# Re-timing of the mamba stages beside the expert stages, with the state scan and the routing each split into smaller stages

A Trainium2 kernel in raw Bass, reviewed for correctness before it was run.

## The reference

~~~python
import numpy as np
import jax
import jax.numpy as jnp
def _softmax(x, axis=-1):
    return jax.nn.softmax(x, axis=axis)
def _gelu(x):
    return jax.nn.gelu(x, approximate=True)
def _silu(x):
    return jax.nn.silu(x)
def _sigmoid(x):
    return jax.nn.sigmoid(x)
def _layernorm(x, axis=-1, eps=1e-05):
    m = jnp.mean(x, axis=axis, keepdims=True)
    v = jnp.var(x, axis=axis, keepdims=True)
    return (x - m) / jnp.sqrt(v + eps)
def _scatter_add(tgt, idx, src, axis=0):
    return tgt.at[idx].add(src)
def _segment_sum(src, seg, n):
    return jax.ops.segment_sum(src, seg, n)
kernel_name = 'mk_early_fusion_d1_tok_img1024_r4_c33859'
def setup_inputs(seed: int=0):
    np.random.seed(seed)
    _w = jnp.asarray
    def _rec_inputs():
        import jax
        import jax.numpy as jnp
        _rk = jax.random.key(seed)
        x = 7.22013e-05 + 1.00017 * jax.random.normal(jax.random.fold_in(_rk, 1), (8, 64, 256, 4), jnp.float32)
        txt = -1.32754e-10 + 0.999995 * jax.random.normal(jax.random.fold_in(_rk, 2), (8, 128, 256), jnp.float32)
        return (x, txt)
    x, txt = _rec_inputs()
    def _L0_tok_setup():
        import jax, jax.numpy as jnp
        import numpy as np
        B, F, L, H, D = (8, 64, 256, 4, 64)
        MODEL = H * F
        WIN = 128
        def _local_mask():
            m = np.ones((L, L), dtype=bool)
            m = np.tril(m, WIN - 1)
            m = np.triu(m, -(WIN - 1))
            return jnp.asarray(m)
        def _flatten(y):
            n = y.shape[0]
            return y.transpose(0, 2, 3, 1).reshape(n, L, -1)
        key = jax.random.key(seed)
        ks = jax.random.split(key, 12)
        s = lambda n: 1.0 / np.sqrt(n)
        xav = np.sqrt(6.0 / (L + L))
        return {'x': jax.random.normal(ks[0], (B, F, L, H), jnp.float32), 'Wq_w': jax.random.normal(ks[1], (D, F), jnp.float32) * s(F), 'Wq_b': jnp.zeros((D,), jnp.float32), 'Wk_w': jax.random.normal(ks[2], (D, F), jnp.float32) * s(F), 'Wk_b': jnp.zeros((D,), jnp.float32), 'Wv_w': jax.random.normal(ks[3], (D, F), jnp.float32) * s(F), 'Wv_b': jnp.zeros((D,), jnp.float32), 'w_bias': jax.random.uniform(ks[4], (L, L), jnp.float32, -xav, xav), 'out_w': jax.random.normal(ks[5], (H * D, MODEL), jnp.float32) * s(H * D), 'out_b': jnp.zeros((MODEL,), jnp.float32), 'ln_g': jnp.ones((MODEL,), jnp.float32), 'ln_b': jnp.zeros((MODEL,), jnp.float32), 'local_mask': _local_mask()}
    _L0_tok_all = _L0_tok_setup()
    _L0_tok_in = {k: v for k, v in _L0_tok_all.items() if k in ('Wq_w', 'Wq_b', 'Wk_w', 'Wk_b', 'Wv_w', 'Wv_b', 'w_bias', 'out_w', 'out_b', 'ln_g', 'ln_b', 'local_mask')}
    del _L0_tok_all
    def _L0_attn_setup():
        import jax, jax.numpy as jnp
        import numpy as np
        B_, L_, D_MODEL = (4, 512, 256)
        EXPAND, D_STATE, D_CONV = (2, 16, 4)
        D_IN = EXPAND * D_MODEL
        DT_RANK = D_MODEL // 16
        LN_EPS = 1e-05
        def _mamba(x, W_in, conv_w, conv_b, W_x, W_dt, b_dt, A_log, D):
            Bb, L, _ = x.shape
            xz = x @ W_in
            x_in, z = (xz[..., :D_IN], xz[..., D_IN:])
            xp = jnp.pad(x_in, ((0, 0), (D_CONV - 1, 0), (0, 0)))
            xc = conv_b
            for k in range(D_CONV):
                xc = xc + xp[:, k:k + L, :] * conv_w[:, k]
            xc = jax.nn.silu(xc)
            dbc = xc @ W_x
            dt = dbc[..., :DT_RANK]
            Bm = dbc[..., DT_RANK:DT_RANK + D_STATE]
            Cm = dbc[..., DT_RANK + D_STATE:]
            delta = jax.nn.softplus(dt @ W_dt + b_dt)
            A = -jnp.exp(A_log)
            u_t = jnp.swapaxes(xc, 0, 1)
            d_t = jnp.swapaxes(delta, 0, 1)
            B_t = jnp.swapaxes(Bm, 0, 1)
            C_t = jnp.swapaxes(Cm, 0, 1)
            def step(h, inp):
                u, d, b, c = inp
                dA = jnp.exp(d[..., None] * A)
                h = h * dA + (d * u)[..., None] * b[:, None, :]
                y = jnp.einsum('bds,bs->bd', h, c)
                return (h, y)
            h0 = jnp.zeros((Bb, D_IN, D_STATE), dtype=x.dtype)
            _, ys = jax.lax.scan(step, h0, (u_t, d_t, B_t, C_t))
            y = jnp.swapaxes(ys, 0, 1) + xc * D
            y = y * jax.nn.silu(z)
            return y @ (W_in[:0, :0] if False else None) if False else y
        key = jax.random.key(seed)
        ks = jax.random.split(key, 8)
        s = 0.02
        x = jax.random.normal(ks[0], (B_, L_, D_MODEL), dtype=jnp.float32)
        W_in = jax.random.normal(ks[1], (D_MODEL, 2 * D_IN), dtype=jnp.float32) * s
        conv_w = jax.random.normal(ks[2], (D_IN, D_CONV), dtype=jnp.float32) * 0.1
        conv_b = jnp.zeros((D_IN,), dtype=jnp.float32)
        W_x = jax.random.normal(ks[3], (D_IN, DT_RANK + 2 * D_STATE), dtype=jnp.float32) * s
        W_dt = jax.random.normal(ks[4], (DT_RANK, D_IN), dtype=jnp.float32) * s
        b_dt = jnp.log(jnp.expm1(jnp.full((D_IN,), 0.01, dtype=jnp.float32)))
        A_log = jnp.log(jnp.broadcast_to(jnp.arange(1, D_STATE + 1, dtype=jnp.float32), (D_IN, D_STATE)))
        Dp = jnp.ones((D_IN,), dtype=jnp.float32)
        W_out = jax.random.normal(ks[5], (D_IN, D_MODEL), dtype=jnp.float32) * s
        gamma = jnp.ones((D_MODEL,), dtype=jnp.float32)
        beta = jnp.zeros((D_MODEL,), dtype=jnp.float32)
        return dict(x=x, W_in=W_in, conv_w=conv_w, conv_b=conv_b, W_x=W_x, W_dt=W_dt, b_dt=b_dt, A_log=A_log, D=Dp, W_out=W_out, gamma=gamma, beta=beta)
    _L0_attn_all = _L0_attn_setup()
    _L0_attn_in = {k: v for k, v in _L0_attn_all.items() if k in ('W_in', 'conv_w', 'conv_b', 'W_x', 'W_dt', 'b_dt', 'A_log', 'D', 'W_out', 'gamma', 'beta')}
    del _L0_attn_all
    def _L0_ffn_setup():
        import jax, jax.numpy as jnp
        import numpy as np
        LOOPS = 2
        NUM_GROUPS = 4
        EXPERTS_PER_GROUP = 2
        NUM_EXPERTS = NUM_GROUPS * EXPERTS_PER_GROUP
        GROUPS_TOP_K = 2
        TOP_K = 1
        RMS_EPS = 1e-06
        EPS = 1e-09
        def _rmsnorm(x, w):
            return x * jax.lax.rsqrt(jnp.mean(x * x, axis=-1, keepdims=True) + RMS_EPS) * w
        def _combine_weights(x_flat, w_macro, w_micro):
            T = x_flat.shape[0]
            macro = jax.nn.softmax(x_flat @ w_macro.T, axis=-1)
            mvals, midx = jax.lax.top_k(macro, GROUPS_TOP_K)
            mvals = mvals / (jnp.sum(mvals, axis=-1, keepdims=True) + EPS)
            micro = jax.nn.softmax(jnp.einsum('td,ged->tge', x_flat, w_micro), axis=-1)
            uvals, uidx = jax.lax.top_k(micro, TOP_K)
            uvals = uvals / (jnp.sum(uvals, axis=-1, keepdims=True) + EPS)
            tok = jnp.arange(T)
            combine = jnp.zeros((T, NUM_EXPERTS), x_flat.dtype)
            for s in range(GROUPS_TOP_K):
                g = midx[:, s]
                wg = mvals[:, s:s + 1]
                li = uidx[tok, g]
                lv = uvals[tok, g]
                eidx = g[:, None] * EXPERTS_PER_GROUP + li
                combine = combine.at[tok[:, None], eidx].add(lv * wg)
            return combine
        key = jax.random.key(seed)
        ks = jax.random.split(key, 6)
        B, S, D, F = (2, 256, 256, 512)
        return {'z': jax.random.normal(ks[0], (B, S, D), jnp.float32), 'norm_w': jnp.ones((D,), jnp.float32), 'w_macro': jax.random.normal(ks[1], (NUM_GROUPS, D), jnp.float32) * D ** (-0.5), 'w_micro': jax.random.normal(ks[2], (NUM_GROUPS, EXPERTS_PER_GROUP, D), jnp.float32) * D ** (-0.5), 'w1': jax.random.normal(ks[3], (NUM_EXPERTS, F, D), jnp.float32) * D ** (-0.5), 'w2': jax.random.normal(ks[4], (NUM_EXPERTS, D, F), jnp.float32) * F ** (-0.5)}
    _L0_ffn_all = _L0_ffn_setup()
    _L0_ffn_in = {k: v for k, v in _L0_ffn_all.items() if k in ('norm_w', 'w_macro', 'w_micro', 'w1', 'w2')}
    del _L0_ffn_all
    return {'x': x, 'txt': txt, 'L0_tok_Wq_w': _L0_tok_in['Wq_w'], 'L0_tok_Wq_b': _L0_tok_in['Wq_b'], 'L0_tok_Wk_w': _L0_tok_in['Wk_w'], 'L0_tok_Wk_b': _L0_tok_in['Wk_b'], 'L0_tok_Wv_w': _L0_tok_in['Wv_w'], 'L0_tok_Wv_b': _L0_tok_in['Wv_b'], 'L0_tok_w_bias': _L0_tok_in['w_bias'], 'L0_tok_out_w': _L0_tok_in['out_w'], 'L0_tok_out_b': _L0_tok_in['out_b'], 'L0_tok_ln_g': _L0_tok_in['ln_g'], 'L0_tok_ln_b': _L0_tok_in['ln_b'], 'L0_tok_local_mask': _L0_tok_in['local_mask'], 'L0_attn_W_in': _L0_attn_in['W_in'], 'L0_attn_conv_w': _L0_attn_in['conv_w'], 'L0_attn_conv_b': _L0_attn_in['conv_b'], 'L0_attn_W_x': _L0_attn_in['W_x'], 'L0_attn_W_dt': _L0_attn_in['W_dt'], 'L0_attn_b_dt': _L0_attn_in['b_dt'], 'L0_attn_A_log': _L0_attn_in['A_log'], 'L0_attn_D': _L0_attn_in['D'], 'L0_attn_W_out': _L0_attn_in['W_out'], 'L0_attn_gamma': _L0_attn_in['gamma'], 'L0_attn_beta': _L0_attn_in['beta'], 'L0_ffn_norm_w': _L0_ffn_in['norm_w'], 'L0_ffn_w_macro': _L0_ffn_in['w_macro'], 'L0_ffn_w_micro': _L0_ffn_in['w_micro'], 'L0_ffn_w1': _L0_ffn_in['w1'], 'L0_ffn_w2': _L0_ffn_in['w2']}
def reference(x, txt, L0_tok_Wq_w, L0_tok_Wq_b, L0_tok_Wk_w, L0_tok_Wk_b, L0_tok_Wv_w, L0_tok_Wv_b, L0_tok_w_bias, L0_tok_out_w, L0_tok_out_b, L0_tok_ln_g, L0_tok_ln_b, L0_tok_local_mask, L0_attn_W_in, L0_attn_conv_w, L0_attn_conv_b, L0_attn_W_x, L0_attn_W_dt, L0_attn_b_dt, L0_attn_A_log, L0_attn_D, L0_attn_W_out, L0_attn_gamma, L0_attn_beta, L0_ffn_norm_w, L0_ffn_w_macro, L0_ffn_w_micro, L0_ffn_w1, L0_ffn_w2):
    import jax
    import jax.numpy as jnp
    def _L0_tok_ref(x, Wq_w, Wq_b, Wk_w, Wk_b, Wv_w, Wv_b, w_bias, out_w, out_b, ln_g, ln_b, local_mask):
        import jax, jax.numpy as jnp
        import numpy as np
        B, F, L, H, D = (8, 64, 256, 4, 64)
        MODEL = H * F
        WIN = 128
        def _local_mask():
            m = np.ones((L, L), dtype=bool)
            m = np.tril(m, WIN - 1)
            m = np.triu(m, -(WIN - 1))
            return jnp.asarray(m)
        def _flatten(y):
            n = y.shape[0]
            return y.transpose(0, 2, 3, 1).reshape(n, L, -1)
        def proj(w, b):
            y = jnp.einsum('nclh,dc->ndlh', x, w) + b[None, :, None, None]
            return _flatten(y)
        q = proj(Wq_w, Wq_b)
        k = proj(Wk_w, Wk_b)
        v = proj(Wv_w, Wv_b)
        wb = w_bias * local_mask.astype(w_bias.dtype)
        ew = jnp.exp(wb)
        ek = jnp.exp(k)
        num = jnp.einsum('ts,nsd->ntd', ew, ek * v)
        den = jnp.einsum('ts,nsd->ntd', ew, ek)
        y = jax.nn.sigmoid(q) * num / den
        h = y @ out_w + out_b + _flatten(x)
        mu = jnp.mean(h, axis=-1, keepdims=True)
        var = jnp.mean(jnp.square(h - mu), axis=-1, keepdims=True)
        return (h - mu) * jax.lax.rsqrt(var + 1e-05) * ln_g + ln_b
    def _L0_attn_ref(x, W_in, conv_w, conv_b, W_x, W_dt, b_dt, A_log, D, W_out, gamma, beta):
        import jax, jax.numpy as jnp
        import numpy as np
        B_, L_, D_MODEL = (4, 512, 256)
        EXPAND, D_STATE, D_CONV = (2, 16, 4)
        D_IN = EXPAND * D_MODEL
        DT_RANK = D_MODEL // 16
        LN_EPS = 1e-05
        def _mamba(x, W_in, conv_w, conv_b, W_x, W_dt, b_dt, A_log, D):
            Bb, L, _ = x.shape
            xz = x @ W_in
            x_in, z = (xz[..., :D_IN], xz[..., D_IN:])
            xp = jnp.pad(x_in, ((0, 0), (D_CONV - 1, 0), (0, 0)))
            xc = conv_b
            for k in range(D_CONV):
                xc = xc + xp[:, k:k + L, :] * conv_w[:, k]
            xc = jax.nn.silu(xc)
            dbc = xc @ W_x
            dt = dbc[..., :DT_RANK]
            Bm = dbc[..., DT_RANK:DT_RANK + D_STATE]
            Cm = dbc[..., DT_RANK + D_STATE:]
            delta = jax.nn.softplus(dt @ W_dt + b_dt)
            A = -jnp.exp(A_log)
            u_t = jnp.swapaxes(xc, 0, 1)
            d_t = jnp.swapaxes(delta, 0, 1)
            B_t = jnp.swapaxes(Bm, 0, 1)
            C_t = jnp.swapaxes(Cm, 0, 1)
            def step(h, inp):
                u, d, b, c = inp
                dA = jnp.exp(d[..., None] * A)
                h = h * dA + (d * u)[..., None] * b[:, None, :]
                y = jnp.einsum('bds,bs->bd', h, c)
                return (h, y)
            h0 = jnp.zeros((Bb, D_IN, D_STATE), dtype=x.dtype)
            _, ys = jax.lax.scan(step, h0, (u_t, d_t, B_t, C_t))
            y = jnp.swapaxes(ys, 0, 1) + xc * D
            y = y * jax.nn.silu(z)
            return y @ (W_in[:0, :0] if False else None) if False else y
        y = _mamba(x, W_in, conv_w, conv_b, W_x, W_dt, b_dt, A_log, D) @ W_out
        h = x + y
        mu = jnp.mean(h, axis=-1, keepdims=True)
        var = jnp.mean(jnp.square(h - mu), axis=-1, keepdims=True)
        return (h - mu) / jnp.sqrt(var + LN_EPS) * gamma + beta
    def _L0_ffn_ref(z, norm_w, w_macro, w_micro, w1, w2):
        import jax, jax.numpy as jnp
        import numpy as np
        LOOPS = 2
        NUM_GROUPS = 4
        EXPERTS_PER_GROUP = 2
        NUM_EXPERTS = NUM_GROUPS * EXPERTS_PER_GROUP
        GROUPS_TOP_K = 2
        TOP_K = 1
        RMS_EPS = 1e-06
        EPS = 1e-09
        def _rmsnorm(x, w):
            return x * jax.lax.rsqrt(jnp.mean(x * x, axis=-1, keepdims=True) + RMS_EPS) * w
        def _combine_weights(x_flat, w_macro, w_micro):
            T = x_flat.shape[0]
            macro = jax.nn.softmax(x_flat @ w_macro.T, axis=-1)
            mvals, midx = jax.lax.top_k(macro, GROUPS_TOP_K)
            mvals = mvals / (jnp.sum(mvals, axis=-1, keepdims=True) + EPS)
            micro = jax.nn.softmax(jnp.einsum('td,ged->tge', x_flat, w_micro), axis=-1)
            uvals, uidx = jax.lax.top_k(micro, TOP_K)
            uvals = uvals / (jnp.sum(uvals, axis=-1, keepdims=True) + EPS)
            tok = jnp.arange(T)
            combine = jnp.zeros((T, NUM_EXPERTS), x_flat.dtype)
            for s in range(GROUPS_TOP_K):
                g = midx[:, s]
                wg = mvals[:, s:s + 1]
                li = uidx[tok, g]
                lv = uvals[tok, g]
                eidx = g[:, None] * EXPERTS_PER_GROUP + li
                combine = combine.at[tok[:, None], eidx].add(lv * wg)
            return combine
        B, S, D = z.shape
        T = B * S
        for _ in range(LOOPS):
            zn = _rmsnorm(z, norm_w)
            x = zn.reshape(T, D)
            combine = _combine_weights(x, w_macro, w_micro)
            h = jax.nn.silu(jnp.einsum('td,efd->tef', x, w1))
            y = jnp.einsum('tef,edf->ted', h, w2)
            mixed = jnp.einsum('ted,te->td', y, combine)
            z = z + mixed.reshape(B, S, D)
        return z
    h = _L0_tok_ref(x, L0_tok_Wq_w, L0_tok_Wq_b, L0_tok_Wk_w, L0_tok_Wk_b, L0_tok_Wv_w, L0_tok_Wv_b, L0_tok_w_bias, L0_tok_out_w, L0_tok_out_b, L0_tok_ln_g, L0_tok_ln_b, L0_tok_local_mask)
    h = jnp.concatenate([h, txt], axis=1)
    h = h + _L0_attn_ref(_layernorm(h, axis=-1), L0_attn_W_in, L0_attn_conv_w, L0_attn_conv_b, L0_attn_W_x, L0_attn_W_dt, L0_attn_b_dt, L0_attn_A_log, L0_attn_D, L0_attn_W_out, L0_attn_gamma, L0_attn_beta)
    h = h + _L0_ffn_ref(_layernorm(h, axis=-1), L0_ffn_norm_w, L0_ffn_w_macro, L0_ffn_w_micro, L0_ffn_w1, L0_ffn_w2)
    return h
_drawn_inputs = setup_inputs
def setup_inputs(seed=0):
    import zlib
    import numpy as np
    out = dict(_drawn_inputs(seed))
    spreads = {'L0_tok_Wq_b': (0.0, 0.667),
     'L0_tok_Wk_b': (0.0, 0.8),
     'L0_tok_Wv_b': (0.0, 0.1),
     'L0_tok_out_b': (0.0, 0.1),
     'L0_tok_ln_g': (1.0, 0.2),
     'L0_tok_ln_b': (0.0, 0.1),
     'L0_attn_conv_b': (0.0, 0.8),
     'L0_attn_b_dt': (-4.600166320800781, 0.6),
     'L0_attn_D': (1.0, 0.6),
     'L0_attn_gamma': (1.0, 0.2),
     'L0_attn_beta': (0.0, 0.1),
     'L0_ffn_norm_w': (1.0, 0.2)}
    factors = {'L0_tok_w_bias': 5.629,
     'L0_attn_W_in': 5.334,
     'L0_attn_conv_w': 7.982,
     'L0_attn_W_x': 8.0,
     'L0_attn_W_dt': 8.0,
     'L0_attn_A_log': 8.0,
     'L0_attn_W_out': 6.027}
    for name, (base, spread) in spreads.items():
        noise = np.random.default_rng([zlib.crc32(name.encode()), seed]).standard_normal(out[name].shape)
        drawn = base * np.exp(spread * noise) if base else spread * noise
        out[name] = jnp.asarray(drawn.astype(out[name].dtype))
    for name, factor in factors.items():
        out[name] = (out[name] * factor).astype(out[name].dtype)
    return out
~~~

## The kernel before

This version passed the check below.

Parts that the change does not touch are left out, as marked.

~~~python
from contextlib import ExitStack
import concourse.bass as bass
from concourse import mybir
F32 = mybir.dt.float32
BF16 = mybir.dt.bfloat16
F16 = mybir.dt.float16
I32 = mybir.dt.int32
ACT = mybir.ActivationFunctionType
ALU = mybir.AluOpType
AX = mybir.AxisListType.X
P = 128
B, F, L, H = 8, 64, 256, 4
LT = 128
D = H * F
T = L + LT
TB = T // P
LB = L // P
KB = D // P
DIN = 2 * D
M = DIN // P
S = 16
R = D // 16
TAPS = 4
G, EPG = 4, 2
E = G * EPG
FF = 512
FB = FF // P
LOOPS = 2
NX = LOOPS * E
LOG = G + E
W_TOP = 2.0 ** 14
LN_EPS, RMS_EPS, TOP_EPS = 1e-5, 1e-6, 1e-9
ROWS = ("out_b", "ln_g", "ln_b", "gamma", "beta")
C_CONV, C_CONVB, C_BDT, C_D, C_A = 0, TAPS, TAPS + 1, TAPS + 2, TAPS + 3
CH = TAPS + 3 + S
BESIDE = [
    (0, "project", 0), (0, "project", 1), (2, "mix", 0), (5, "turn_mixed", 0), (6, "mix_out", 0),
    (12, "turn_x2", 0), (13, "widen_x", 0), (13, "widen_x", 1), (13, "widen_x", 2), (13, "widen_x", 3),
    (13, "u", 0), (13, "u", 1), (14, "u", 2), (15, "u", 3), (16, "states_in", 0), (17, "delta", 0),
    (18, "widen_z", 0), (20, "ln", 0),
] + [(20 + 2 * k, "scan", k) for k in range(S)] + [(57, "mamba_out", 0), (62, "route", 0), (62, "logits", 0)]
def schedule(mamba, experts):
    beside = [(at, name, k) for at, name, k in BESIDE if mamba]
    steps = [("load", 0)] if mamba else []
    if not experts:
        order = [(name, k) for _, name, k in beside]
        at = order.index(("mix", 0))
        for e in range(E):
            order.insert(at, ("w1_max", e))
            at += 1 + e % 2
        order.insert(order.index(("turn_x2", 0)), ("w1_scale", 0))
        at = order.index(("turn_x2", 0)) + 1
        for e in range(E):
            order.insert(at, ("w1_split", e))
            at += 2
        steps += order
    else:
        units = []
        for n in range(1, NX + 1):
            ups = [("up", n, 0), ("up", n, 1)] if n < NX else []
            downs = [("down", n - 1, 0), ("down", n - 1, 1)]
            if n == E:
                units += downs + [("route", 1)] + ups[:1] + [("logits", 1)] + ups[1:] + [("weigh", 1)]
            else:
                for j in range(2):
                    units += ups[j:j + 1] + downs[j:j + 1]
        units.append(("store", 0))
        done = 0
        for unit in units:
            while beside and beside[0][0] <= done:
                steps.append(beside.pop(0)[1:])
            steps.append(unit)
            done += unit[0] in ("up", "down")
        steps += [one[1:] for one in beside]
    steps = [one if len(one) == 2 else (one[0], one[1:]) for one in steps]
    if mamba:
        steps += [("up", (NX, 0)), ("up", (NX, 1)), ("weigh", 0), ("handover", 0)]
    placed = []
    for name, k in steps:
        placed.append((name, k))
        if name == "scan" and k:
            placed.append(("sum_y", k - 1))
    return placed
def fusion_kernel(nc, x, txt, w_qkv, w_bias_t, mask_t, out_w, rows, w_in, chan, w_x, w_dt, w_out,
                  w_route, norm_w, w1, w2, ident, pick, lower, out):
    with ExitStack() as ctx:
        def sb(name, shape, dt=F32):
            return ctx.enter_context(nc.sbuf_tensor(name, shape, dt))
        def pb(name, shape):
            return ctx.enter_context(nc.psum_tensor(name, shape, F32))
        sems = {}
        def sem(name):
            sems[name] = ctx.enter_context(nc.semaphore(name))
            return sems[name]
        W1 = sb("W1", [P, 2, E, KB, FF], F16)
        W2 = sb("W2", [P, E, FB, D])
        WIN = sb("WIN", [P, KB, 2 * DIN])
        WX = sb("WX", [P, M, P])
        WDT = sb("WDT", [R, DIN])
        WOUT = sb("WOUT", [P, M, D])
        OW = sb("OW", [P, KB, D])
        WQ = sb("WQ", [F + 1, 4 * F])
        EWT = sb("EWT", [P, LB, L])
        ROW = sb("ROW", [P, len(ROWS), D])
        CHAN = sb("CHAN", [P, M, CH])
        WRF = sb("WRF", [P, KB, LOG])
        WR = sb("WR", [P, 2, KB, LOG], F16)
        NW = sb("NW", [P, KB])
        WMAX = sb("WMAX", [P, E + 1, KB])
        TOPW = sb("TOPW", [P, 4])
        WSCALE = sb("WSCALE", [P, KB])
        UNSCALE = sb("UNSCALE", [P, 1])
        IDENT = sb("IDENT", [P, P])
        PICKF = sb("PICKF", [P, 2 * S])
        PICK = sb("PICK", [P, 2 * S], BF16)
        LOWER = sb("LOWER", [P, TB, G * G])
        HALF = sb("HALF", [P, TB])
        X = sb("X", [F + 1, H, L])
        YTT = sb("YTT", [P, KB, L])
# ... lines 120 to 122 left out
        STAT = sb("STAT", [P, TB, 6])
        MV = sb("MV", [P, TB, 2])
        VE = sb("VE", [P, TB])
        RSTD = sb("RSTD", [P, TB])
        U = sb("U", [P, M, T])
        SZ = sb("SZ", [P, M, T])
        DT = sb("DT", [R, T])
        BC3 = sb("BC3", [P, T], BF16)
        DEL = sb("DEL", [P, M, T])
        DU = sb("DU", [P, M, T])
        Y = sb("Y", [P, M, T])
        DA = sb("DA", [P, 2, M, T])
        DB = sb("DB", [P, M, T])
        HS = sb("HS", [P, M, T])
        HC = sb("HC", [P, 2, M, T])
        XB, EX, CONV = DB, HS, HS
        OPE, LNO = HC[:, 0], HC[:, 1]
        scratch = HC[:, :, :, :].rearrange("p a m t -> p (a m t)")
        EK = scratch[:, 0:1024].rearrange("p (b n) -> p b n", b=LB)
        SG = scratch[:, 1024:1536].rearrange("p (b n) -> p b n", b=LB)
        RES = scratch[:, 1536:2048].rearrange("p (b n) -> p b n", b=LB)
        YT = scratch[:, 2048:2560].rearrange("p (b n) -> p b n", b=LB)
        DD = scratch[:, 2560:3072].rearrange("p (b n) -> p b n", b=LB)
        REST = scratch[:, 2048:2048 + T]
        HI = scratch[:, 2560:2560 + T // 2].bitcast(BF16)
        MASK = scratch[:, 0:LB * L].bitcast(I32).rearrange("p (b n) -> p b n", b=LB)
        H2 = sb("H2", [P, TB, D])
        Z = sb("Z", [P, TB, D])
        ZN = sb("ZN", [P, TB, D])
        OUT = scratch[:, 0:TB * D].rearrange("p (b n) -> p b n", b=TB)
        ZNT = sb("ZNT", [P, LOOPS, 2, KB, T], F16)
        HH = sb("HH", [P, 2, FB, T])
        STAGE = HH[:, :, :, :].rearrange("p a f t -> p (a f t)").rearrange("p (s k n) -> p s k n", s=3, k=KB)
        SS = sb("SS", [P, TB])
        SSE = sb("SSE", [P, TB])
        RMS = sb("RMS", [P, TB])
        LG = sb("LG", [P, TB, LOG])
        PR = sb("PR", [P, TB, LOG])
        MX = sb("MX", [P, TB, 1 + G])
        SM = sb("SM", [P, TB, 1 + G])
        RK = sb("RK", [P, 2, TB, G * G])
        RANK = sb("RANK", [P, TB, G])
        TOP = sb("TOP", [P, 6, TB, G])
        TS = sb("TS", [P, 2, TB])
        YS = sb("YS", [P, TB, D])
        COMB = sb("COMB", [P, LOOPS, TB, E])
        HP = pb("HP", [P, 2, 512])
        YP = pb("YP", [P, 2, 512])
        MP = pb("MP", [P, 4, 512])
        def y_out(tb):
            return YP[:, tb // 2, (tb % 2) * D:(tb % 2 + 1) * D]
        BANKS = (3, 0, 1, 3)
        ZTP = (MP[:, 2:4], HP)
        LGP = (MP[:, 1, D:D + TB * LOG], YP[:, 1, D:D + TB * LOG])
        weights_in = ctx.enter_context(nc.semaphore("weights_in"))
        first_x_in = ctx.enter_context(nc.semaphore("first_x_in"))
        w2_in = ctx.enter_context(nc.semaphore("w2_in"))
        mask_in = ctx.enter_context(nc.semaphore("mask_in"))
        v_prep = ctx.enter_context(nc.semaphore("v_prep"))
        prepared = ctx.enter_context(nc.semaphore("prepared"))
        prep_chain = ctx.enter_context(nc.semaphore("prep_chain"))
        arrived = ctx.enter_context(nc.semaphore("arrived"))
        go = ctx.enter_context(nc.semaphore("go"))
        sp_seen = ctx.enter_context(nc.semaphore("sp_seen"))
# ... lines 187 to 259 left out
        assert last - first + 1 == len(sems)
        def run(eng, emit, meet):
            emit(eng, 0, True, False)
            meet(eng, 0)
# ... lines 264 to 266 left out
            emit(eng, B, False, True)
        def meet(eng, i):
            eng.drain().then_inc(arrived, 1)
            eng.wait_ge(go, i + 1)
        block = ctx.enter_context(nc.Block())
        @block.sync
        def _(sp):
            loads = [(WQ[:, :], w_qkv), (EWT[:, :, :], w_bias_t), (OW[:, :, :], out_w),
                     (ROW[:, :, :], rows), (IDENT[:, :], ident), (WIN[:, :, :], w_in),
# ... lines 276 to 280 left out
            for dst, src in loads:
                sp.dma_start(dst, src).then_inc(weights_in, 16)
            def emit(eng, i, mamba, experts):
                for stage, _k in schedule(mamba, experts):
                    if stage == "load":
# ... lines 286 to 304 left out
                    if stage == "store":
# ... lines 306 to 311 left out
                        eng.wait_ge(stored, 16)
            def meet_sp(eng, i):
                turn = i + 1 if isinstance(i, int) else eng.snap(i + 1)
                eng.sem_inc(arrived, 1)
# ... lines 316 to 318 left out
        @block.tensor
        def _(pe):
            pe.wait_ge(prepared, 3)
            pe.wait_ge(first_x_in, 16)
            def emit(pe, i, mamba, experts):
                ahead = 1 if experts else NX
                def mix_matmul(out_, lhsT, rhs, k, n):
                    return nc.tensor.matmul(out_, lhsT, rhs, start=(k == 0), stop=(k == n - 1))
                def second_layer(n, half):
                    if n:
                        pe.wait_ge(silued, FB * (n + 1 - ahead))
# ... lines 330 to 339 left out
                for stage, k in schedule(mamba, experts):
# ... lines 341 to 391 left out
                    elif stage == "widen_z":
                        for m in range(M):
                            if m < M - 1:
                                pe.wait_ge(xb_made, M if m == 0 else m + 1)
                            else:
                                pe.wait_ge(sz_made, 1)
# ... lines 398 to 412 left out
                    elif stage == "mamba_out":
# ... lines 414 to 418 left out
                        mm.then_inc(mamba_projected, 1)
                    elif stage == "route":
                        if k:
                            pe.wait_ge(silued, FB * (E - ahead))
# ... lines 423 to 427 left out
                        mm.then_inc(zn_turned[k], 1)
                    elif stage == "logits":
                        pe.wait_ge(znt_low[k], 1)
                        for tb in range(TB):
# ... lines 432 to 436 left out
                        mm.then_inc(logits_done[k], 1)
                    elif stage == "up":
                        n, half = k
                        if half == 0 and n % E == 0:
                            pe.wait_ge(znt_low[n // E % LOOPS], 1)
                        for fb in (2 * half, 2 * half + 1):
                            before = FB * (n - ahead) + fb - 2
                            if before >= 0 and (n % E or half):
                                pe.wait_ge(silued, before + 1)
                            for kb in range(KB):
# ... lines 447 to 454 left out
        def _(act):
            act.wait_ge(weights_in, 16 * 14)
            act.wait_ge(prep_chain, 1)
            nc.scalar.activation(EWT[:, :, :], EWT[:, :, :], ACT.Exp).then_inc(prepared, 1)
            nc.scalar.activation(CHAN[:, :, C_A:], CHAN[:, :, C_A:], ACT.Exp).then_inc(prep_chain, 1)
            act.wait_ge(prep_chain, 2)
            nc.scalar.mul(CHAN[:, :, C_A:], CHAN[:, :, C_A:], -1.0).then_inc(prepared, 1)
            act.wait_ge(prepared, 3)
            def emit(act, i, mamba, experts):
                ahead = 1 if experts else NX
                for stage, k in schedule(mamba, experts):
                    if stage == "project":
                        act.wait_ge(proj_done, k + 1)
                        pj = MP[:, 2 * k:2 * k + 2, :].rearrange("p b (h n) -> p (b h) n", n=D)
                        nc.scalar.activation(EK[:, k, D:].rearrange("p (h n) -> p h n", h=H), pj[:, :, F:2 * F],
                                             ACT.Exp).then_inc(k_exped, 1)
                        nc.scalar.activation(SG[:, k, :].rearrange("p (h n) -> p h n", h=H), pj[:, :, 0:F],
                                             ACT.Exp, scale=-1.0).then_inc(q_exped, 1)
                    elif stage == "turn_mixed":
                        act.wait_ge(yt_turned, 1)
                        nc.scalar.activation(YTT[:, :, :].rearrange("p k t -> p (k t)"), MP[:, 2, :],
                                             ACT.Copy).then_inc(ytt_copied, 1)
                    elif stage == "turn_x2":
                        act.wait_ge(x2_turned, 1)
                        nc.scalar.activation(X2T[:, :, :], MP[:, 0:KB, 0:T], ACT.Copy).then_inc(x2t_copied, 1)
                    elif stage == "u":
                        act.wait_ge(conv_done, k + 1)
                        nc.scalar.activation(U[:, k, :], CONV[:, k, :], ACT.Silu).then_inc(u_made, 1)
                    elif stage == "widen_z":
                        for m in range(M):
                            act.wait_ge(z_widened, m + 1)
                            nc.scalar.activation(SZ[:, m, :], MP[:, BANKS[m], 0:T], ACT.Silu).then_inc(sz_made, 1)
                    elif stage == "states_in":
                        act.wait_ge(dbc_done, 1)
                        nc.scalar.activation(DT[:, :], MP[0:R, 2, 0:T], ACT.Copy).then_inc(dt_copied, 1)
                    elif stage == "delta":
                        act.wait_ge(u_made, M)
                        for m in range(M):
                            act.wait_ge(delta_done, m + 1)
                            nc.scalar.activation(XB[:, m, :], MP[:, BANKS[m], 0:T], ACT.Identity,
                                                 bias=CHAN[:, m, C_BDT:C_BDT + 1]).then_inc(xb_made, 1)
                        act.wait_ge(xb_made, M)
                        nc.scalar.activation(EX[:, :, :], XB[:, :, :], ACT.Abs).then_inc(s_chain, 1)
                        act.wait_ge(s_chain, 1)
                        nc.scalar.activation(EX[:, :, :], EX[:, :, :], ACT.Exp, scale=-1.0).then_inc(ex_made, 1)
                    elif stage == "ln":
                        act.wait_ge(ope_made, 1)
                        nc.scalar.activation(LNO, OPE, ACT.Ln).then_inc(ln_made, 1)
                    elif stage == "scan":
                        if k == 0:
                            act.wait_ge(del_made, 1)
                        if k >= 2:
                            act.wait_ge(scanned, k - 1)
                        for m in range(M):
                            ins = nc.scalar.activation(DA[:, k % 2, m, 1:], DEL[:, m, 1:], ACT.Exp,
                                                       scale=CHAN[:, m, C_A + k:C_A + k + 1])
                        ins.then_inc(da_made, 1)
                    elif stage == "route":
                        for tb in range(TB if k else 0):
                            act.wait_ge(y_added, TB * (E - 1) + tb + 1)
                            nc.scalar.activation(ZN[:, tb, :], Z[:, tb, :], ACT.Square,
                                                 accum_out=SS[:, tb:tb + 1]).then_inc(squares, 1)
                        act.wait_ge(zn_turned[k], 1)
                        nc.scalar.activation(ZNT[:, k, 0], ZTP[k][:, :, 0:T], ACT.Copy).then_inc(znt_high[k], 1)
                    elif stage == "weigh":
                        act.wait_ge(lg_shifted[k], 2)
                        nc.scalar.activation(PR[:, :, :], LG[:, :, :], ACT.Exp).then_inc(lg_exped[k], 1)
                    elif stage == "down" and k[0] % E < E - 1:
                        n, half = k
                        for tb in range(2 * half, min(2 * half + 2, TB)):
                            act.wait_ge(y_done, 2 * n + half + 1)
                            if n:
                                act.wait_ge(y_added, TB * (n - 1) + tb + 1)
                            if n == E and tb == 0:
                                act.wait_ge(weighed[1], 1)
                            nc.scalar.activation(YS[:, tb, :], y_out(tb), ACT.Copy,
                                                 scale=COMB[:, n // E, tb, n % E:n % E + 1]).then_inc(y_scaled, 1)
                    elif stage == "up":
                        n, half = k
                        if half == 0:
                            if experts and n >= 2:
                                act.wait_ge(y_done, 2 * (n - 1))
                            if not experts:
                                act.wait_ge(w1_low, KB * E)
                        for fb in (2 * half, 2 * half + 1):
                            act.wait_ge(hidden, FB * (n - ahead) + fb + 1)
                            nc.scalar.activation(HH[:, n % 2, fb, :], HP[:, fb % 2, 0:T], ACT.Silu,
                                                 scale=UNSCALE[:, 0:1]).then_inc(silued, 1)
                    elif stage == "w1_split":
                        act.wait_ge(w1_scaled, 1)
                        act.wait_ge(w1_in[(E + k) % 3], 16 * ((E + k) // 3 + 1))
                        for kb in range(KB):
                            nc.scalar.activation(W1[:, 0, k, kb, :], STAGE[:, (E + k) % 3, kb, :], ACT.Copy,
                                                 scale=WSCALE[:, kb:kb + 1]).then_inc(w1_high, 1)
                    elif stage == "handover":
                        act.wait_ge(z_made, 1)
                        if experts:
                            act.wait_ge(out_made, 1)
                        nc.scalar.activation(H2[:, :, :], H1[:, :, :], ACT.Copy).then_inc(h2_copied, 1)
            run(act, emit, meet)
        @block.vector
        def _(dve):
# ... lines 557 to 560 left out
            v.tensor_copy(PICK[:, :], PICKF[:, :]).then_inc(v_prep, 1)
            v.memset(DA[:, :, :, 0:1], 0.0).then_inc(v_prep, 1)
            v.memset(BC3[0:32, :], 0.0).then_inc(v_prep, 1)
            v.memset(HALF[:, :], -0.5).then_inc(v_prep, 1)
# ... lines 565 to 568 left out
            def emit(dve, i, mamba, experts):
                count = [0]
                def link(ins):
                    count[0] += 1
                    ins.then_inc(v_chain, 1)
                    dve.wait_ge(v_chain, count[0])
                def variance(src, var):
                    for tb in range(TB if src is not None else 0):
                        ins = v.bn_stats(STAT[:, tb, :], src[:, tb, :])
                        if tb < TB - 1:
                            ins.then_inc(v_chain, 1)
                            count[0] += 1
                    link(ins)
                    for tb in range(TB):
                        ins = v.bn_aggr(MV[:, tb, :], STAT[:, tb, :])
                        if tb < TB - 1:
                            ins.then_inc(v_chain, 1)
                            count[0] += 1
                    link(ins)
                    v.tensor_scalar(VE[:, :], MV[:, :, 1], LN_EPS, None, ALU.add).then_inc(var, 1)
                def normalise(dst, src, blocks, rstd):
                    dve.wait_ge(rstd, 1)
                    for tb in range(blocks):
                        ins = v.tensor_scalar(dst[:, tb, :], src[:, tb, :], MV[:, tb, 0:1], RSTD[:, tb:tb + 1],
                                              ALU.subtract, ALU.mult)
                        if tb < blocks - 1:
                            ins.then_inc(v_chain, 1)
                            count[0] += 1
                    return ins
                def add_expert(n, half):
                    for tb in range(2 * half, min(2 * half + 2, TB)):
                        dve.wait_ge(y_done, 2 * n + half + 1)
                        dve.wait_ge(y_added, TB * n)
                        v.scalar_tensor_tensor(out=Z[:, tb, :], in0=y_out(tb), scalar=COMB[:, n // E, tb, n % E:n % E + 1],
                                               in1=Z[:, tb, :], op0=ALU.mult, op1=ALU.add).then_inc(y_added, 1)
                def wide(ap):
                    return ap.rearrange("p m t -> p (m t)")
                for stage, k in schedule(mamba, experts):
                    if stage == "project":
                        pj = MP[:, 2 * k:2 * k + 2, :].rearrange("p b (h n) -> p (b h) n", n=D)
                        dve.wait_ge(k_exped, k + 1)
# ... lines 610 to 613 left out
                        v.tensor_tensor(RES[:, k, :].rearrange("p (h n) -> p h n", h=H),
                                        ROW[:, 0, :].rearrange("p (h n) -> p h n", h=H),
                                        pj[:, :, 3 * F:4 * F], ALU.add).then_inc(res_made, 1)
                    elif stage == "mix":
                        dve.wait_ge(q_exped, LB)
                        dve.wait_ge(mixed, LB)
# ... lines 620 to 622 left out
                        v.tensor_tensor(YT[:, :, :], DD[:, :, :], MP[:, 0:LB, 0:D], ALU.mult).then_inc(yt_made, 1)
                    elif stage == "mix_out":
                        dve.wait_ge(out_projected, 1)
                        dve.wait_ge(res_made, LB)
# ... lines 627 to 633 left out
                        normalise(X2, H1, TB, rstd2).then_inc(x2_made, 1)
                    elif stage == "widen_x":
                        dve.wait_ge(widened, k + 1)
                        xin = MP[:, (k + 2) % 4, 0:T]
                        link(v.tensor_scalar(CONV[:, k, :], xin, CHAN[:, k, TAPS - 1:TAPS],
                                             CHAN[:, k, C_CONVB:C_CONVB + 1], ALU.mult, ALU.add))
                        for j in range(1, TAPS):
                            ins = v.scalar_tensor_tensor(out=CONV[:, k, j:], in0=xin[:, 0:T - j],
                                                         scalar=CHAN[:, k, TAPS - 1 - j:TAPS - j],
                                                         in1=CONV[:, k, j:], op0=ALU.mult, op1=ALU.add)
                            if j < TAPS - 1:
                                link(ins)
                            else:
                                ins.then_inc(conv_done, 1)
                    elif stage == "states_in":
                        dve.wait_ge(dt_copied, 1)
                        for q in (1, 2, 3):
# ... lines 651 to 657 left out
                                link(v.tensor_tensor(BC3[a:b, :], src, HI[a:b, :], ALU.subtract))
                                continue
                            link(v.tensor_tensor(REST[a:b, :], src, HI[a:b, :], ALU.subtract))
                            link(v.tensor_copy(HI[a:b, :], REST[a:b, :]))
                            v.tensor_tensor(BC3[a:b, :], REST[a:b, :], HI[a:b, :], ALU.subtract).then_inc(bc_split, 1)
                    elif stage == "delta":
                        dve.wait_ge(ex_made, 1)
                        v.tensor_scalar(OPE, EX[:, :, :], 1.0, None, ALU.add).then_inc(ope_made, 1)
                        dve.wait_ge(ope_made, 1)
                        link(v.scalar_tensor_tensor(out=wide(EX[:, :, :]), in0=wide(OPE), scalar=-1.0, in1=wide(EX[:, :, :]),
                                                    op0=ALU.add, op1=ALU.subtract))
                        dve.wait_ge(ln_made, 1)
                        link(v.tensor_tensor(EX[:, :, :], LNO, EX[:, :, :], ALU.subtract))
                        v.scalar_tensor_tensor(out=wide(DEL[:, :, :]), in0=wide(XB[:, :, :]), scalar=0.0,
                                               in1=wide(EX[:, :, :]), op0=ALU.max, op1=ALU.add).then_inc(del_made, 1)
                        dve.wait_ge(del_made, 1)
                        dve.wait_ge(u_made, M)
                        link(v.tensor_tensor(DU[:, :, :], DEL[:, :, :], U[:, :, :], ALU.mult))
                    elif stage == "scan":
                        dve.wait_ge(bc_cast, k + 1)
                        if k:
                            dve.wait_ge(scanned, k)
                        v.tensor_tensor(DB[:, :, :], DU[:, :, :],
                                        MP[:, k % 2, 0:T].unsqueeze(1).to_broadcast([P, M, T]), ALU.mult)\
                            .then_inc(db_made, 1)
                        dve.wait_ge(da_made, k + 1)
                        dve.wait_ge(db_made, k + 1)
                        if k:
                            dve.wait_ge(hc_made, k)
                        v.tensor_tensor_scan(wide(HS[:, :, :]), wide(DA[:, k % 2]), wide(DB[:, :, :]), 0.0,
                                             ALU.mult, ALU.add).then_inc(scanned, 1)
                        dve.wait_ge(scanned, k + 1)
                        if k >= 2:
                            dve.wait_ge(y_summed, k - 1)
                        v.tensor_tensor(HC[:, k % 2], HS[:, :, :],
                                        MP[:, 2 + k % 2, 0:T].unsqueeze(1).to_broadcast([P, M, T]), ALU.mult)\
                            .then_inc(hc_made, 1)
                    elif stage == "mamba_out":
                        dve.wait_ge(y_summed, S - 1)
                        dve.wait_ge(hc_made, S)
                        link(v.tensor_tensor(Y[:, :, :], Y[:, :, :], HC[:, (S - 1) % 2], ALU.add))
                        v.tensor_tensor(Y[:, :, :], Y[:, :, :], SZ[:, :, :], ALU.mult).then_inc(y_gated, 1)
                        dve.wait_ge(mamba_projected, 1)
                        link(v.tensor_tensor(X2[:, 0:2, :], X2[:, 0:2, :],
                                             MP[:, 0, :].rearrange("p (b n) -> p b n", b=2), ALU.add))
                        link(v.tensor_tensor(X2[:, 2, :], X2[:, 2, :], MP[:, 1, 0:D], ALU.add))
                        variance(X2, var3)
                        link(normalise(X2, X2, TB, rstd3))
                        link(v.tensor_tensor(X2[:, :, :], X2[:, :, :],
                                             ROW[:, 3:4, :].to_broadcast([P, TB, D]), ALU.mult))
# ... lines 708 to 731 left out
                                             ALU.bitwise_and))
                        link(v.reciprocal(TOPW[:, 3:4], TOPW[:, 2:3]))
                        link(v.tensor_scalar(UNSCALE[:, :], TOPW[:, 2:3], 1.0 / W_TOP, None, ALU.mult))
                        link(v.tensor_scalar(WSCALE[:, :], NW[:, :], TOPW[:, 3:4], W_TOP, ALU.mult, ALU.mult))
                        v.tensor_tensor(WRF[:, :, :], WRF[:, :, :], WSCALE[:, :].unsqueeze(2).to_broadcast([P, KB, LOG]),
                                        ALU.mult).then_inc(w1_scaled, 1)
                        dve.wait_ge(w1_scaled, 1)
                        link(v.tensor_copy(WR[:, 0], WRF[:, :, :]))
                        link(v.tensor_tensor(WR[:, 1], WRF[:, :, :], WR[:, 0], ALU.subtract))
                    elif stage == "route":
                        if k:
                            dve.wait_ge(squares, TB)
                            v.tensor_scalar(SSE[:, :], SS[:, :], 1.0 / D, RMS_EPS, ALU.mult, ALU.add)\
                                .then_inc(ms_made[1], 1)
                        dve.wait_ge(rms_made[k], 1)
                        for tb in range(TB):
                            v.tensor_scalar(ZN[:, tb, :], (Z if k else X2)[:, tb, :], RMS[:, tb:tb + 1], None,
                                            ALU.mult).then_inc(zn_made[k], 1)
                        dve.wait_ge(znt_high[k], 1)
                        v.tensor_tensor(ZNT[:, k, 1], ZTP[k][:, :, 0:T], ZNT[:, k, 0], ALU.subtract)\
                            .then_inc(znt_low[k], 1)
                    elif stage == "weigh":
                        dve.wait_ge(logits_done[k], 1)
                        lgp = LGP[k].rearrange("p (b n) -> p b n", b=TB)
                        link(v.tensor_scalar(LG[:, :, :], lgp, UNSCALE[:, 0:1], None, ALU.mult))
                        link(v.tensor_reduce(MX[:, :, 0], LG[:, :, 0:G], AX, ALU.max))
                        link(v.tensor_reduce(MX[:, :, 1:],
                                             LG[:, :, G:].rearrange("p b (g e) -> p b g e", e=EPG), AX, ALU.max))
                        v.tensor_tensor(LG[:, :, 0:G], LG[:, :, 0:G], MX[:, :, 0:1].to_broadcast([P, TB, G]),
                                        ALU.subtract).then_inc(lg_shifted[k], 1)
                        v.tensor_tensor(LG[:, :, G:].rearrange("p b (g e) -> p b g e", e=EPG),
                                        LG[:, :, G:].rearrange("p b (g e) -> p b g e", e=EPG),
                                        MX[:, :, 1:].unsqueeze(3).to_broadcast([P, TB, G, EPG]),
                                        ALU.subtract).then_inc(lg_shifted[k], 1)
                        dve.wait_ge(lg_exped[k], 1)
                        macro = PR[:, :, 0:G]
                        micro = PR[:, :, G:].rearrange("p b (g e) -> p b g e", e=EPG)
# ... lines 769 to 799 left out
                    elif stage == "w1_split":
                        dve.wait_ge(w1_high, KB * (k + 1))
                        slot = STAGE[:, (E + k) % 3]
                        for kb in range(KB):
                            v.scalar_tensor_tensor(out=W1[:, 1, k, kb, :], in0=slot[:, kb, :], scalar=WSCALE[:, kb:kb + 1],
                                                   in1=W1[:, 0, k, kb, :], op0=ALU.mult, op1=ALU.subtract)\
                                .then_inc(w1_low, 1)
                    elif stage == "down" and k[0] % E == E - 1:
                        add_expert(*k)
                    elif stage == "store":
                        dve.wait_ge(y_added, TB * NX)
                        v.tensor_tensor(OUT[:, :, :], H2[:, :, :], Z[:, :, :], ALU.add).then_inc(out_made, 1)
                    elif stage == "handover":
                        if experts:
                            dve.wait_ge(out_made, 1)
                        link(v.tensor_copy(Z[:, :, :], X2[:, :, :]))
            run(dve, emit, meet)
        @block.gpsimd
        def _(pool):
            pool.wait_ge(prepared, 3)
            def emit(pool, i, mamba, experts):
                g = nc.gpsimd
                def power(dst, src, var, rstd, n):
                    pool.wait_ge(var, n)
                    g.tensor_tensor(dst, src, HALF[:, :], ALU.pow).then_inc(rstd, 1)
                for stage, k in schedule(mamba, experts):
                    if stage == "mix_out":
                        power(RSTD[:, :], VE[:, :], var1, rstd1, 1)
                        pool.wait_ge(h1_scaled, 1)
# ... lines 829 to 833 left out
                        power(RSTD[:, :], VE[:, :], var2, rstd2, 1)
                    elif stage == "states_in":
                        pool.wait_ge(u_made, M)
                        for m in range(M):
                            g.tensor_scalar(Y[:, m, :], U[:, m, :], CHAN[:, m, C_D:C_D + 1], None, ALU.mult)\
                                .then_inc(y_started, 1)
                        pool.wait_ge(y_started, M)
# ... lines 841 to 857 left out
                    elif stage == "w1_scale":
                        pool.wait_ge(top_in, 1)
                        g.partition_all_reduce(TOPW[:, 1:2], TOPW[:, 0:1], P, bass.bass_isa.ReduceOp.max)\
                            .then_inc(top_out, 1)
            def meet_pool(pool, i):
                pool.wait_ge(arrived, 4)
                pool.drain()
# ... lines 865 to 867 left out
            run(pool, emit, meet_pool)
def _blocks(a, p=P):
    import numpy as np
    return np.ascontiguousarray(np.moveaxis(a.reshape(-1, p, *a.shape[1:]), 0, 1))
def kernel(**inputs):
# ... lines 873 to 921 left out
    args = [nc.dram_tensor(f"in_{k}", v.shape, mybir.dt.from_np(v.dtype), kind="ExternalInput").ap()
            for k, v in arrays.items()]
    args.append(nc.dram_tensor("out_h", (B, T, D), F32, kind="ExternalOutput").ap())
# ... lines 925 to 928 left out
~~~

## The change

The mamba work of the next batch element is placed earlier beside the expert layers of the current one, so that its tail no longer runs after the last expert. ScalarE makes the scan decays two states at a time in a new "decay" stage. VectorE's scan step becomes "scan_in", "scan_run" and "scan_out", and in the combined trips the pieces of state 5 fill VectorE's waits inside the second routing. Routing is cut into "square", "route" and "low", and the weighing for the next element moves ahead of its first up-projection.

~~~diff
--- before.py
+++ after.py
@@ -33,16 +33,22 @@
 ROWS = ("out_b", "ln_g", "ln_b", "gamma", "beta")
 C_CONV, C_CONVB, C_BDT, C_D, C_A = 0, TAPS, TAPS + 1, TAPS + 2, TAPS + 3
 CH = TAPS + 3 + S
 BESIDE = [
-    (0, "project", 0), (0, "project", 1), (2, "mix", 0), (5, "turn_mixed", 0), (6, "mix_out", 0),
-    (12, "turn_x2", 0), (13, "widen_x", 0), (13, "widen_x", 1), (13, "widen_x", 2), (13, "widen_x", 3),
-    (13, "u", 0), (13, "u", 1), (14, "u", 2), (15, "u", 3), (16, "states_in", 0), (17, "delta", 0),
-    (18, "widen_z", 0), (20, "ln", 0),
-] + [(20 + 2 * k, "scan", k) for k in range(S)] + [(57, "mamba_out", 0), (62, "route", 0), (62, "logits", 0)]
+    (0, "project", 0), (0, "project", 1), (1, "mix", 0), (3, "turn_mixed", 0), (4, "mix_out", 0),
+    (9, "turn_x2", 0), (10, "widen_x", 0), (10, "widen_x", 1), (10, "widen_x", 2), (10, "widen_x", 3),
+    (10, "u", 0), (10, "u", 1), (11, "u", 2), (12, "u", 3), (13, "states_in", 0), (14, "delta", 0),
+    (15, "widen_z", 0), (15, "ln", 0),
+]
+for pair in range(S // 2):
+    BESIDE += [(19 + 4 * pair, "decay", 2 * pair), (19 + 4 * pair, "scan", 2 * pair), (21 + 4 * pair, "scan", 2 * pair + 1)]
+BESIDE += [(54, "mamba_out", 0), (60, "square", 0), (60, "route", 0), (60, "low", 0), (61, "logits", 0), (61, "weigh", 0)]
+BETWEEN = 5
 def schedule(mamba, experts):
     beside = [(at, name, k) for at, name, k in BESIDE if mamba]
     steps = [("load", 0)] if mamba else []
+    def piece(name):
+        return [(name, BETWEEN)] if mamba else []
     if not experts:
         order = [(name, k) for _, name, k in beside]
         at = order.index(("mix", 0))
         for e in range(E):
@@ -59,9 +65,10 @@
         for n in range(1, NX + 1):
             ups = [("up", n, 0), ("up", n, 1)] if n < NX else []
             downs = [("down", n - 1, 0), ("down", n - 1, 1)]
             if n == E:
-                units += downs + [("route", 1)] + ups[:1] + [("logits", 1)] + ups[1:] + [("weigh", 1)]
+                units += downs + piece("scan_in") + [("square", 1), ("route", 1)] + piece("scan_run")
+                units += [("low", 1)] + piece("scan_out") + ups[:1] + [("logits", 1)] + ups[1:] + [("weigh", 1)]
             else:
                 for j in range(2):
                     units += ups[j:j + 1] + downs[j:j + 1]
         units.append(("store", 0))
@@ -73,14 +80,17 @@
             done += unit[0] in ("up", "down")
         steps += [one[1:] for one in beside]
     steps = [one if len(one) == 2 else (one[0], one[1:]) for one in steps]
     if mamba:
-        steps += [("up", (NX, 0)), ("up", (NX, 1)), ("weigh", 0), ("handover", 0)]
+        steps += [("up", (NX, 0)), ("up", (NX, 1)), ("handover", 0)]
     placed = []
     for name, k in steps:
         placed.append((name, k))
-        if name == "scan" and k:
-            placed.append(("sum_y", k - 1))
+        if name == "scan":
+            if k != BETWEEN or not experts:
+                placed += [("scan_in", k), ("scan_run", k), ("scan_out", k)]
+            if k:
+                placed.append(("sum_y", k - 1))
     return placed
 def fusion_kernel(nc, x, txt, w_qkv, w_bias_t, mask_t, out_w, rows, w_in, chan, w_x, w_dt, w_out,
                   w_route, norm_w, w1, w2, ident, pick, lower, out):
     with ExitStack() as ctx:
@@ -499,22 +509,24 @@
                         nc.scalar.activation(EX[:, :, :], EX[:, :, :], ACT.Exp, scale=-1.0).then_inc(ex_made, 1)
                     elif stage == "ln":
                         act.wait_ge(ope_made, 1)
                         nc.scalar.activation(LNO, OPE, ACT.Ln).then_inc(ln_made, 1)
-                    elif stage == "scan":
+                    elif stage == "decay":
                         if k == 0:
                             act.wait_ge(del_made, 1)
-                        if k >= 2:
-                            act.wait_ge(scanned, k - 1)
-                        for m in range(M):
-                            ins = nc.scalar.activation(DA[:, k % 2, m, 1:], DEL[:, m, 1:], ACT.Exp,
-                                                       scale=CHAN[:, m, C_A + k:C_A + k + 1])
-                        ins.then_inc(da_made, 1)
-                    elif stage == "route":
-                        for tb in range(TB if k else 0):
+                        for kk in (k, k + 1):
+                            if kk >= 2:
+                                act.wait_ge(scanned, kk - 1)
+                            for m in range(M):
+                                ins = nc.scalar.activation(DA[:, kk % 2, m, 1:], DEL[:, m, 1:], ACT.Exp,
+                                                           scale=CHAN[:, m, C_A + kk:C_A + kk + 1])
+                            ins.then_inc(da_made, 1)
+                    elif stage == "square" and k:
+                        for tb in range(TB):
                             act.wait_ge(y_added, TB * (E - 1) + tb + 1)
                             nc.scalar.activation(ZN[:, tb, :], Z[:, tb, :], ACT.Square,
                                                  accum_out=SS[:, tb:tb + 1]).then_inc(squares, 1)
+                    elif stage == "low":
                         act.wait_ge(zn_turned[k], 1)
                         nc.scalar.activation(ZNT[:, k, 0], ZTP[k][:, :, 0:T], ACT.Copy).then_inc(znt_high[k], 1)
                     elif stage == "weigh":
                         act.wait_ge(lg_shifted[k], 2)
@@ -672,21 +684,23 @@
                                                in1=wide(EX[:, :, :]), op0=ALU.max, op1=ALU.add).then_inc(del_made, 1)
                         dve.wait_ge(del_made, 1)
                         dve.wait_ge(u_made, M)
                         link(v.tensor_tensor(DU[:, :, :], DEL[:, :, :], U[:, :, :], ALU.mult))
-                    elif stage == "scan":
+                    elif stage == "scan_in":
                         dve.wait_ge(bc_cast, k + 1)
                         if k:
                             dve.wait_ge(scanned, k)
                         v.tensor_tensor(DB[:, :, :], DU[:, :, :],
                                         MP[:, k % 2, 0:T].unsqueeze(1).to_broadcast([P, M, T]), ALU.mult)\
                             .then_inc(db_made, 1)
+                    elif stage == "scan_run":
                         dve.wait_ge(da_made, k + 1)
                         dve.wait_ge(db_made, k + 1)
                         if k:
                             dve.wait_ge(hc_made, k)
                         v.tensor_tensor_scan(wide(HS[:, :, :]), wide(DA[:, k % 2]), wide(DB[:, :, :]), 0.0,
                                              ALU.mult, ALU.add).then_inc(scanned, 1)
+                    elif stage == "scan_out":
                         dve.wait_ge(scanned, k + 1)
                         if k >= 2:
                             dve.wait_ge(y_summed, k - 1)
                         v.tensor_tensor(HC[:, k % 2], HS[:, :, :],
@@ -746,8 +760,9 @@
                         dve.wait_ge(rms_made[k], 1)
                         for tb in range(TB):
                             v.tensor_scalar(ZN[:, tb, :], (Z if k else X2)[:, tb, :], RMS[:, tb:tb + 1], None,
                                             ALU.mult).then_inc(zn_made[k], 1)
+                    elif stage == "low":
                         dve.wait_ge(znt_high[k], 1)
                         v.tensor_tensor(ZNT[:, k, 1], ZTP[k][:, :, 0:T], ZNT[:, k, 0], ALU.subtract)\
                             .then_inc(znt_low[k], 1)
                     elif stage == "weigh":
~~~

## The check

The check is the build for the chip, then a run in the instruction-level simulator with its race detector on. The run must end, and the outputs must be finite and agree with the reference within bounds. The ways it can end:

A. it passes
B. a data race: two accesses to the same memory (SBUF, PSUM or DRAM) that nothing orders, a PSUM bank conflict among them
C. a semaphore race: a wait that different increments can meet, or an increment or clear that is not ordered with a wait and can change what the wait sees
D. deadlock or hang: instructions wait on each other for ever, whether the build finds the cycle, the simulator stops, or the run times out
E. NaN or inf turns up in an output or on the way
F. wrong values: finite, but they differ from the reference by more than the check allows
G. a read of memory that was never written or still holds another tile's data, or an access out of bounds
H. the build refuses the kernel: no space, an operand or instruction that the hardware rules do not allow, or a check of the builder such as low-precision accumulation
I. the chip stops the program with an error

## The review, before the run

The arithmetic is unchanged. What can break is order: a cyclic wait, or a buffer that was protected only by the old order.

**Expanded schedule, combined trip.** By the end of n=7, `done` is 28. The sequence is then:
- `down 7 0`; at 29 `scan 5` and `sum_y 4`; `down 7 1`.
- `scan_in 5`, `square 1`, `route 1`, `scan_run 5`, `low 1`, `scan_out 5`, `up 8 0`.
- At 31 `decay 6`, `scan 6` with its three pieces, `sum_y 5`; then `logits 1`, `up 8 1`, `weigh 1`.

`k != BETWEEN or not experts` drops the automatic pieces of state 5 only where `piece` supplies them. Every state is therefore scanned once in each mamba trip. The experts-only trip gets no pieces.

**Deadlock.** All engines follow one list, so a wait on an earlier or the same step cannot close a cycle.
- `decay 6` needs `scanned` 5 and then 6. The sixth comes from `scan_run 5`, which is earlier.
- `scan_run 5` needs `da_made` 6, from `decay 4` at 27.
- `scan_out 5` needs `y_summed` 4, from `sum_y 3`, placed with scan 4.
- `scan_in 5` needs `bc_cast` 6. TensorE's scan 5 sits before `down 7 1`.
- `low 1` on VectorE needs `znt_high[1]`. ScalarE reaches it straight after `square 1`.
- One visible wait points forward: VectorE's "delta" waits for `ln_made`, and "ln" comes later. Between them ScalarE has only `widen_z` and expert work with n < 7, none of which needs VectorE. Safe.

**DA.** Slot `kk % 2` was last read by scan kk-2, and `act.wait_ge(scanned, kk - 1)` covers both halves of a pair. `da_made` still rises once per state.

**DB, HS, HC.** `scan_in` waits `scanned` k before overwriting DB. `scan_run` waits `db_made` k+1, and `hc_made` k before overwriting HS. `scan_out` waits `scanned` k+1 and `y_summed` k-1. Separating the pieces keeps every wait. Nothing in route 1 touches these buffers.

**PSUM.** State 5 keeps MP bank 3 in use across route 1, whose transposes go to HP and whose logits go to YP bank 1. TensorE's scan 6 uses MP 0 and 2. `up 8 0` waits `znt_low[1]`, which follows both reads of HP. The upper half of YP bank 1 is written only after VectorE has finished `down 7 1`. `logits 0` uses MP bank 1 after mamba_out's read, ordered through `zn_made` and `znt_low[0]`.

**Earlier route 0 and weigh 0.** `square 0`, `route 0` and `low 0` come at 60, before `down 15 0`. `logits 0` and `weigh 0` come at 61, before `down 15 1`.
- `ZNT[:, 0]` is read only by ups 1 to 7 here, and those have finished.
- `COMB[:, 0]` is read by downs 0 to 7; `down 15` reads `COMB[:, 1]`. ScalarE's reads reach VectorE through `y_scaled`, GpSimd and `y_added`.
- LG and PR from `weigh 1` are finished before VectorE starts `weigh 0`. ScalarE writes PR only after `lg_shifted[0]` is 2.
- ZN, RMS and SSE from route 1 are ordered through `znt_high[1]` and `ms_made[0]`.

**Up 16.** Half 0 has no `silued` wait, but `down 15` already waited for 60 silus, so HP is free.

**Mamba-only trip.** The order up to "ln" is identical. That trip already ran these stages without expert work between them, so the old spacing was not what protected the mamba buffers.

**Counts.** `squares` is 3. ScalarE's square waits are `y_added` 22 to 24, supplied by VectorE's adds for expert 7. `link` counts in emission order, so moving stages does not disturb `v_chain`.

**Build and numerics.** Shapes, dtypes and operands are unchanged. `square 0` has no handler and does nothing, as the old ScalarE loop did for k=0.

**Least trusted.** The hidden TensorE "scan" waits, around the stretched state 5. The natural guard `hc_made` k-1 holds, and even `hc_made` k would not block.

Chances: A 0.89, B 0.04, C 0.01, D 0.03, E 0.005, F 0.01, G 0.005, H 0.005, I 0.005.

Forecast: A.

## The result

The version passed the check.

## Which parts matter

Each of these was run through the same check:

- the change without its part at lines 45 to 63 (from `if not experts:`) of the kernel before: deadlocked ("DeadlockException: Deadlock detected! / simulate(): machine quiescent with 57 timeline(s) still parked — deadlock: /   core 0 I-2332: parked on SemWait { wait: SyncWait { sync_type: semaphore, id: 193, ant_name: Some("hidden"), wait_mode: sem_ge_imm, wait_value: Some(29), wait_reg: None }, receive_overhead_ns: 8 }")
- the change without its part at lines 503 to 517 (from `elif stage == "scan":`) of the kernel before: passed the check

## Why

The change moves stages in one step list that every engine walks and leaves the arithmetic alone. It holds because the list has the steps that the split handlers need, and because the semaphore waits moved with their instructions.

**List and handlers.** Restoring the old lines 45 to 63 puts back `units += downs + [("route", 1)] + ups[:1] ...`, with no `square 1`, `low 1` or pieces of state 5. That run deadlocked.
- In code order, VectorE's `route 1` comes first. It waits `squares`, TB, which ScalarE now gives only in `square 1`, a step no longer in the list.
- `up 8 0` comes later. There TensorE's code waits `znt_low[1]`, which only VectorE's missing `low 1` gives, and ScalarE waits `hidden`. Where TensorE itself stopped is not shown; its part of `route 1` is partly left out.
- The printed wait of 29 is `FB * (n - ahead) + fb + 1` with n = 8, fb = 0, ahead = 1.
- The message names only ScalarE's wait. VectorE's and TensorE's are read from the code.

**State 5.** `if k != BETWEEN or not experts` drops its automatic pieces only in the trips where `piece` puts them in, so `scanned` rises once per state.
- After `down 7 1`, `done` is 30 and the pieces follow. `scan 5` stands at 29, before them. `decay 6` and `scan 6` stand at 31, after `up 8 0`.
- The margin is thin. The loop also places entries before units that do not raise `done`. With base 18 in place of 19, pair 3 would stand at 30, ahead of the pieces. VectorE's `scan_in` 6 would then wait `scanned` 6, which only its own later `scan_run` 5 gives: a deadlock. This was not run.

**DA.** Within a trip, slot `kk % 2` is refilled only after `act.wait_ge(scanned, kk - 1)`, and `scan_run` waits `dve.wait_ge(da_made, k + 1)`. The run without the part at lines 503 to 517 keeps ScalarE's old `scan` and `route` handlers in the new list, and it passed. Making the decays in pairs and splitting ScalarE's share of the routing are therefore not needed to pass this check.

**DB, HS, HC.**
- `scan_in` waits `scanned` k before it overwrites DB.
- `scan_run` waits `hc_made` k before it overwrites HS.
- `scan_out` waits `dve.wait_ge(y_summed, k - 1)` before it reuses a slot of HC.

The routing code shown between the pieces writes ZN, SS, SSE and ZNT in SBUF, not these buffers. Dropping the `y_summed` wait in the split would have removed the visible guard of HC (not run).

**PSUM.** State 5 holds MP bank 3 across the second routing. That routing turns into HP (`ZTP[1]`) and puts its logits in the upper half of YP bank 1. `up 8 0` waits `znt_low[1]`, so it rewrites HP only after both reads of it.

**Earlier route 0 and weigh 0.** They now stand at 60 and 61, around `down 15 0`. They write `ZNT[:, 0]` and `COMB[:, 0]`. In the combined trip the current element's `ZNT[:, 0]` is last read by up 7 and its `COMB[:, 0]` by down 7, while down 15 uses `COMB[:, 1]`. If weighing overwrote a shared COMB, or stood before down 7, live expert weights would be replaced (not run).

**Forward wait.** VectorE's `delta` waits `ln_made`, and ScalarE's `ln` comes later in the list. Between them ScalarE has `widen_z` and, in the combined trip, one expert unit. Neither shows a need for VectorE.

**Not settled.** No run changes the new BESIDE numbers, moves a piece, or undoes VectorE's split alone. TensorE's scan and logits code and GpSimd's sums are wholly or partly left out. That their guards suffice rests on the passing run with the race detector on.

## On a chip

The pass shows order and values, not speed, and the shorter time that the re-timing aims at rests on nothing shown. The Trainium skill's page "PSUM — Partial Sum Buffer" says the chip does not arbitrate two engines on one bank and quadrant at the same time but raises an error; no run of the new interleaving of scans, routing and expert layers on a chip is shown.

## The review in hindsight

The forecast was right. The step that decided it was writing out the combined trip around experts 7 and 8 with `done` counted. It showed state 5 scanned once, and `scanned` 6 coming from `scan_run 5` before `decay 6`. The bank and COMB checks covered much of the rest; the lines left out stayed open.

One real flaw and one gap remain. "a wait on an earlier or the same step cannot close a cycle" is too broad: two engines inside one step can wait for each other, so those waits need their own look. The review also did not measure the margin of the placement. Pair 3 at 30 instead of 31 would stand before the pieces and stop VectorE on its own later scan. This follows from the printed loop and was not run. The place named as least trusted, TensorE's scan waits, is in lines left out, so neither doubt nor trust could be settled there.

## What to carry to other kernels

When engines walk one shared step list and a stage is split, check that every new stage name is in the list for every kind of trip that needs it, and that each semaphore's producer still has a step that runs. The run with the old `units` line for n = 8 and the new handlers deadlocked for want of exactly that. Write out the expanded list around the moved pieces with real counts. ScalarE's paired decays change when the engine does its work, and here the check passed without them. Before leaving out such a part elsewhere, check the waits of the producer and of the consumers of each buffer, and the step order.
